# A change to a kernel

A Trainium2 kernel in Tile for eight cores. Each change is traced through the code before it is run; then its result is given, and at the end why.

## The inputs

From the reference program:

~~~python
kernel_name = 'mk_seq_preln_d1_jaxref_r4_7a8758'
~~~

The reference program's inputs, by name, type and shape, before any split over the cores:

~~~text
L0_attn_x_bld: bfloat16 [2, 2048, 256]
L0_attn_Wq: bfloat16 [256, 16, 64]
L0_attn_Wkv_down: bfloat16 [256, 64]
L0_attn_Wk_up: bfloat16 [64, 16, 64]
L0_attn_Wv_up: bfloat16 [64, 16, 64]
L0_attn_Wout: bfloat16 [16, 64, 256]
L0_ffn_router_W: bfloat16 [2, 256, 6]
L0_ffn_router_b: bfloat16 [2, 6]
L0_ffn_gate_bias: bfloat16 [2, 6]
L0_ffn_exp_Wup: bfloat16 [6, 256, 256]
L0_ffn_exp_bup: bfloat16 [6, 256]
L0_ffn_exp_Wg: bfloat16 [6, 256, 256]
L0_ffn_exp_bg: bfloat16 [6, 256]
L0_ffn_exp_Wdown: bfloat16 [6, 256, 256]
L0_ffn_exp_bdown: bfloat16 [6, 256]
L0_ffn_share_Wup: bfloat16 [256, 512]
L0_ffn_share_bup: bfloat16 [512]
L0_ffn_share_Wg: bfloat16 [256, 256]
L0_ffn_share_bg: bfloat16 [256]
L0_ffn_share_Wdown: bfloat16 [256, 256]
L0_ffn_share_bdown: bfloat16 [256]
L0_ffn_norm_w: bfloat16 [2, 256]
~~~

## The kernel

This version passes the check below.

~~~python
import concourse.bass as bass
from concourse import mybir
from concourse.kernels.custom_comms.mesh import tile_mesh_allgather_device
BF = mybir.dt.bfloat16
F = mybir.dt.float32
R = mybir.dt.float32r
H = mybir.dt.float16
AF = mybir.ActivationFunctionType
ALU = mybir.AluOpType
AX = mybir.AxisListType
GROUPS = [list(range(8))]
NE = 6
ET = mybir.EngineType
def input_shard_spec():
    return {"L0_attn_x_bld": ("core_a", None, None)}
def kernel(tc, ins, outs):
    nc = tc.nc
    A = {k.replace("L0_attn_", "").replace("L0_ffn_", ""): v for k, v in ins.items()}
    out = outs[0]
    x = A["x_bld"]
    pid = nc.partition_id()
    jj = pid % 4
    with (
        tc.manual_schedule(engines={ET.PE, ET.Activation, ET.DVE, ET.Pool}),
        tc.sbuf_pool(name="w", bufs=1) as W,
        tc.sbuf_pool(name="wk", bufs=2) as wk,
        tc.sbuf_pool(name="sm", bufs=4) as sm,
        tc.psum_pool(name="ps_f", bufs=2) as ps_f,
    ):
        with (
            tc.sbuf_pool(name="ap", bufs=1) as AP,
            tc.sbuf_pool(name="pp", bufs=4) as ppool,
            tc.psum_pool(name="ps_s", bufs=2) as ps_s,
            tc.psum_pool(name="ps_o", bufs=2) as ps_o,
        ):
            xT = AP.tile([128, 2, 2048], BF, name="xT")
            xt = AP.tile([128, 16, 256], BF, name="xt")
            xtv = x.rearrange("b (k p) d -> b p k d", p=128)
            wqT = AP.tile([128, 8, 256], BF, name="wqT")
            wkv = AP.tile([128, 2, 64], BF, name="wkv")
            wku = AP.tile([64, 1024], BF, name="wku")
            xo = W.tile([128, 4, 256], BF, name="xo")
            xv = x.rearrange("b (t i f) d -> b i t f d", i=128, f=4)
            def load_rows(c):
                nc.sync.dma_start(out=xt[:, 4 * c:4 * c + 4, :], in_=xtv[0, :, 4 * c:4 * c + 4, :])
            def load_cols(c):
                nc.scalar.dma_start_transpose(out=xT[:, :, 512 * c:512 * c + 512], in_=x[0, 512 * c:512 * c + 512, :])
            load_rows(0)
            load_cols(0)
            nc.sync.dma_start(out=wkv[:], in_=A["Wkv_down"].rearrange("(k p) c -> p k c", p=128))
            nc.scalar.dma_start_transpose(out=wqT[:], in_=A["Wq"].rearrange("d h c -> d (h c)"))
            nc.sync.dma_start(out=wku[:], in_=A["Wk_up"].rearrange("c h k -> c (h k)"))
            nc.sync.dma_start(out=xo[:], in_=xv[0, :, :, bass.ds(jj, 1), :].rearrange("i t f d -> i t (f d)"))
            load_rows(1)
            for c in range(1, 4):
                load_cols(c)
            wvu = AP.tile([64, 1024], BF, name="wvu")
            nc.sync.dma_start(out=wvu[:], in_=A["Wv_up"].rearrange("c h k -> c (h k)"))
            wo = AP.tile([128, 8, 256], BF, name="wo")
            nc.sync.dma_start(out=wo[:], in_=A["Wout"].rearrange("(m a) k o -> (a k) m o", a=2))
            load_rows(2)
            load_rows(3)
            wgb = AP.tile([128, 14, 256], BF, name="wgb")
            nc.sync.dma_start(out=wgb[:, 12:14, :], in_=A["share_Wg"].rearrange("(k p) i -> p k i", p=128))
            wupT = AP.tile([128, 2, 1536], BF, name="wupT")
            supT = AP.tile([128, 4, 256], BF, name="supT")
            nc.sync.dma_start_transpose(out=supT[:], in_=A["share_Wup"][:, :])
            ewu = A["exp_Wup"].rearrange("e h i -> (e h) i")
            for c in range(3):
                nc.sync.dma_start(out=wgb[:, 4 * c:4 * c + 4, :], in_=A["exp_Wg"][2 * c:2 * c + 2, :, :].rearrange("e (k p) i -> p (e k) i", p=128))
                nc.sync.dma_start_transpose(out=wupT[:, :, 512 * c:512 * c + 512], in_=ewu[512 * c:512 * c + 512, :])
            rw = AP.tile([128, 2, 2, 6], BF, name="rw")
            nc.sync.dma_start(out=rw[:], in_=A["router_W"].rearrange("j (k p) e -> p j k e", p=128))
            bias_r = AP.tile([30, 128], BF, name="bias_r")
            nc.sync.dma_start(out=bias_r[0:12, :], in_=A["exp_bup"].rearrange("e (f p) -> (e f) p", p=128))
            nc.sync.dma_start(out=bias_r[12:24, :], in_=A["exp_bg"].rearrange("e (f p) -> (e f) p", p=128))
            nc.sync.dma_start(out=bias_r[24:28, :], in_=A["share_bup"].rearrange("(f p) -> f p", p=128))
            nc.sync.dma_start(out=bias_r[28:30, :], in_=A["share_bg"].rearrange("(f p) -> f p", p=128))
            bd = AP.tile([7, 256], BF, name="bd")
            nc.sync.dma_start(out=bd[0:6, :], in_=A["exp_bdown"][:, :])
            nc.sync.dma_start(out=bd[6:7, :], in_=A["share_bdown"].rearrange("(a o) -> a o", a=1))
            rb_b = W.tile([128, 12], BF, name="rb_b")
            nc.sync.dma_start(out=rb_b[:], in_=A["router_b"].rearrange("(a j) e -> a (j e)", a=1).to_broadcast([128, 12]))
            gb_b = W.tile([128, 12], BF, name="gb_b")
            nc.sync.dma_start(out=gb_b[:], in_=A["gate_bias"].rearrange("(a j) e -> a (j e)", a=1).to_broadcast([128, 12]))
            nw = W.tile([128, 512], BF, name="nw")
            nc.sync.dma_start(out=nw[:], in_=A["norm_w"].rearrange("(a j) e -> a (j e)", a=1).to_broadcast([128, 512]))
            wup = W.tile([128, 12, 256], R, name="wup")
            sup = W.tile([128, 2, 512], R, name="sup")
            wgm = W.tile([128, 16, 256], R, name="wgm")
            wd = W.tile([128, 14, 256], R, name="wd")
            def load_ffn(n):
                if n == 0:
                    nc.gpsimd.dma_start(out=sup[:], in_=A["share_Wup"].rearrange("(k p) i -> p k i", p=128))
                elif n == 4:
                    nc.gpsimd.dma_start(out=wd[:, 12:14, :], in_=A["share_Wdown"].rearrange("(k p) i -> p k i", p=128))
                else:
                    dst, nm, e0 = (wup, "exp_Wup", 2 * n - 2) if n < 4 else (wd, "exp_Wdown", 2 * n - 10)
                    nc.gpsimd.dma_start(out=dst[:, 2 * e0:2 * e0 + 4, :], in_=A[nm][e0:e0 + 2, :, :].rearrange("e (k p) i -> p (e k) i", p=128))
            idf = W.tile([128, 128], F, name="idf")
            nc.gpsimd.memset(idf[:], 0.0)
            nc.gpsimd.affine_select(out=idf[:], in_=idf[:], compare_op=ALU.not_equal, fill=1.0, base=0, pattern=[[-1, 128]], channel_multiplier=1)
            idb = AP.tile([128, 128], BF, name="idb")
            idh = W.tile([128, 128], H, name="idh")
            onesm = AP.tile([128, 128], BF, name="onesm")
            nc.vector.memset(onesm[:], 1.0 / 256)
            mhalf = W.tile([128, 4], F, name="mhalf")
            nc.vector.memset(mhalf[:], -0.5)
            bk = AP.tile([128, 8, 128], BF, name="bk")
            nc.vector.memset(bk[:], 0.0)
            nc.vector.tensor_copy(idb[:], idf[:])
            nc.vector.tensor_copy(idh[:], idf[:])
            lat1 = AP.tile([128, 16, 66], BF, name="lat1")
            nc.gpsimd.memset(lat1[:, :, 64:66], 1.0)
            tri = AP.tile([128, 32, 4], BF, name="tri")
            nc.gpsimd.memset(tri[:], 1.0)
            nc.gpsimd.affine_select(out=tri[:].rearrange("p u f -> p (u f)"), in_=tri[:].rearrange("p u f -> p (u f)"), compare_op=ALU.is_ge, fill=0.0, base=0, pattern=[[1, 128]], channel_multiplier=-1)
            mask = AP.tile([128, 32], BF, name="mask")
            nc.gpsimd.tensor_copy(mask[:], tri[:, :, bass.ds(jj, 1)].rearrange("p u f -> p (u f)"))
            pdiag = {}
            for r in (1, 2, 3):
                for k in range(2):
                    pdiag[r, k] = AP.tile([128, 2, 4, 128], BF, name=f"pd{r}_{k}")
            bv = AP.tile([128, 8, 128], BF, name="bv")
            def ff(shape, dt=F):
                return ps_f.tile(shape, dt, tag="ff", name="ff")
            def rsqrt(dst, src, mul, eps, n):
                ve = sm.tile([128, 4], F, tag="ve", name="ve")
                nc.vector.tensor_scalar(ve[:, 0:n], src, mul, eps, op0=ALU.mult, op1=ALU.add)
                nc.gpsimd.tensor_tensor(dst, ve[:, 0:n], mhalf[:, 0:n], op=ALU.pow)
            def stats(mv, src):
                st = sm.tile([128, 6], F, tag="st", name="st")
                nc.vector.bn_stats(st[:], src)
                nc.vector.bn_aggr(mv, st[:])
            qT = AP.tile([128, 4, 8, 128], H, name="qT")
            latT = AP.tile([128, 16, 128], H, name="latT")
            M = AP.tile([128, 2, 8, 128], H, name="M")
            wkc = AP.tile([128, 2, 2, 64], H, name="wkc")
            N = W.tile([128, 8, 256], H, name="N")
            mvo = sm.tile([128, 4, 2], F, tag="mvo", bufs=1, name="mvo")
            rso = sm.tile([128, 4], F, tag="rso", bufs=1, name="rso")
            early = [True]
            def copy2(dst, src):
                (nc.scalar.copy if early[0] else nc.vector.tensor_copy)(dst, src)
            def keys(c):
                mv = sm.tile([128, 4, 2], F, tag="mvk", name="mv")
                rs = sm.tile([128, 4], F, tag="rsk", name="rs")
                for i in range(4):
                    stats(mv[:, i, :], xt[:, 4 * c + i, :])
                    if i == 1:
                        yield
                rsqrt(rs[:], mv[:, :, 1], 1.0, 1e-5, 4)
                yield
                pl = ff([128, 4, 128])
                for i in range(4):
                    kt = 4 * c + i
                    for k in range(2):
                        nc.tensor.matmul(pl[:, i, :], xT[:, k, 128 * kt:128 * kt + 128], wkc[:, k, :, :].rearrange("p d c -> p (d c)"), start=(k == 0), stop=(k == 1))
                yield
                ld = wk.tile([128, 4, 128], H, tag="ld", name="ld")
                nc.vector.tensor_tensor(ld[:], pl[:], rs[:].unsqueeze(2).to_broadcast([128, 4, 128]), op=ALU.mult)
                nc.gpsimd.tensor_copy(lat1[:, 4 * c:4 * c + 4, 0:64], ld[:, :, 0:64])
                yield
                pt = ff([128, 4, 128], H)
                for i in range(4):
                    nc.tensor.transpose(pt[:, i, :], ld[:, i, :], idh[:])
                yield
                copy2(latT[:, 4 * c:4 * c + 4, :], pt[:])
            def q_block(t):
                xn = wk.tile([128, 256], H, tag="xn", name="xn")
                nc.vector.tensor_scalar(xn[:], xo[:, t, :], mvo[:, t, 0:1], rso[:, t:t + 1], op0=ALU.subtract, op1=ALU.mult)
                yield
                pt = ff([128, 2, 128], H)
                for k in range(2):
                    nc.tensor.transpose(pt[:, k, :], xn[:, 128 * k:128 * k + 128], idh[:])
                yield
                xnT = wk.tile([128, 2, 128], H, tag="xnT", name="xnT")
                copy2(xnT[:], pt[:])
                yield
                for q in range(2):
                    pq = ff([128, 4, 128])
                    for m in range(4):
                        for k in range(2):
                            nc.tensor.matmul(pq[:, m, :], M[:, k, 4 * q + m, :], xnT[:, k, :], start=(k == 0), stop=(k == 1))
                    yield
                    (nc.vector.tensor_copy if q == 0 else copy2)(qT[:, t, 4 * q:4 * q + 4, :], pq[:])
            def prep_out():
                nc.gpsimd.memset(bv[:], 0.0)
                pv = ff([128, 8, 64], BF)
                for m in range(8):
                    nc.tensor.transpose(pv[:, m, :], wvu[:, 128 * m:128 * m + 128], idb[0:64, 0:64])
                yield
                nc.vector.tensor_copy(bv[0:64, :, 0:64], pv[0:64, :, :])
                nc.vector.tensor_copy(bv[64:128, :, 64:128], pv[64:128, :, :])
                yield
                for q in range(4):
                    pn = ff([128, 2, 256])
                    for m in range(2):
                        nc.tensor.matmul(pn[:, m, :], bv[:, 2 * q + m, :], wo[:, 2 * q + m, :], start=True, stop=True)
                    yield
                    nc.vector.tensor_copy(N[:, 2 * q:2 * q + 2, :], pn[:])
            rwf = W.tile([128, 2, 2, 6], F, name="rwf")
            biasb = AP.tile([128, 30], BF, name="biasb")
            bias = W.tile([128, 30], F, name="bias")
            bgm = W.tile([128, 8, 2], F, name="bgm")
            bdr = W.tile([7, 256], H, name="bdr")
            iota = W.tile([128, 8], F, name="iota")
            def gblk(u):
                return 2 * u if u < 6 else 12
            def bup_col(u):
                return 2 * u if u < 6 else 24 + 2 * (u - 6)
            def prep_ffn():
                nc.vector.tensor_copy(rwf[:], rw[:])
                nc.gpsimd.iota(iota[:], pattern=[[1, 8]], base=0, channel_multiplier=0, allow_small_or_imprecise_dtypes=True)
                pb = ff([128, 30], BF)
                nc.tensor.transpose(pb[:], bias_r[:], idb[0:30, 0:30])
                nc.vector.tensor_copy(bdr[:], bd[:])
                yield
                nc.vector.tensor_copy(biasb[:], pb[:])
                nc.vector.tensor_copy(bias[:], biasb[:])
                yield
                pm = ff([128, 8, 2])
                for u in range(8):
                    for f in range(2):
                        for k in range(2):
                            c = bup_col(u) + k
                            nc.tensor.matmul(pm[:, u, f:f + 1], wgb[:, gblk(u) + k, 128 * f:128 * f + 128], biasb[:, c:c + 1], start=(k == 0), stop=(k == 1))
                    if u == 3:
                        yield
                yield
                nc.vector.tensor_tensor(bgm[:, 0:6, :], pm[:, 0:6, :], bias[:, 12:24].rearrange("p (u f) -> p u f", f=2), op=ALU.add)
                nc.vector.tensor_tensor(bgm[:, 6:8, :], pm[:, 6:8, :], bias[:, 28:30].unsqueeze(1).to_broadcast([128, 2, 2]), op=ALU.add)
            def merge():
                for u in [6, 7, 0, 1, 2, 3, 4, 5]:
                    pm = ff([128, 2, 256])
                    for hb in range(2):
                        for k in range(2):
                            lhs = wupT[:, k, 256 * u + 128 * hb:256 * u + 128 * hb + 128] if u < 6 else supT[:, 2 * (u - 6) + k, 128 * hb:128 * hb + 128]
                            nc.tensor.matmul(pm[:, hb, :], lhs, wgb[:, gblk(u) + k, :], start=(k == 0), stop=(k == 1))
                        yield
                    nc.vector.tensor_copy(wgm[:, 2 * u:2 * u + 2, :], pm[:])
            x2 = W.tile([128, 4, 256], F, name="x2")
            xf = W.tile([128, 4, 256], F, name="xf")
            xTf = [W.tile([128, 2, 256], F, name=f"xTf{X}") for X in range(2)]
            xTr = [W.tile([128, 2, 256], R, name=f"xTr{X}") for X in range(2)]
            OT = [W.tile([128, 8, 128], H, name=f"OT{i}") for i in range(2)]
            def turn(t):
                X, tb = divmod(t, 2)
                pt = ff([128, 2, 128])
                for k in range(2):
                    nc.tensor.transpose(pt[:, k, :], xf[:, t, 128 * k:128 * k + 128], idf[:])
                yield
                nc.vector.tensor_copy(xTf[X][:, :, 128 * tb:128 * tb + 128], pt[:])
                nc.gpsimd.tensor_copy(xTr[X][:, :, 128 * tb:128 * tb + 128], xTf[X][:, :, 128 * tb:128 * tb + 128])
            steps = []
            for t in range(4):
                order = [4 * t + r for r in range(4)] + list(range(4 * t))
                for g in range(2):
                    for n, kt in enumerate(order):
                        steps.append((t, g, kt, n == 0, n == len(order) - 1))
            S_of, P_of, O_of = {}, {}, {}
            def scores(i):
                t, g, kt, _, _ = steps[i]
                r = max(kt - 4 * t, 0)
                S = ps_s.tile([128, 2, 512], F, tag="S", name="S")
                for b in range(2):
                    nc.tensor.matmul(S[:, b, 0:4 * (128 - 32 * r)], latT[64 * b:64 * b + 64, kt, :], qT[64 * b:64 * b + 64, t, 4 * g:4 * g + 4, 32 * r:128], start=True, stop=True)
                S_of[i] = S
            def expo(i):
                t, g, kt, _, _ = steps[i]
                r = max(kt - 4 * t, 0)
                w = 128 - 32 * r
                S = S_of.pop(i)
                P = pdiag[r, g] if r else ppool.tile([128, 2, 4, 128], BF, tag="P", name="P")
                nc.scalar.activation(P[:, :, :, 32 * r:128], S[:, :, 0:4 * w].rearrange("p b (i q) -> p b i q", q=w), AF.Exp)
                if kt >= 4 * t:
                    strip = P[:].rearrange("p b i q -> p (b i) q")[:, :, 32 * r:32 * r + 32]
                    nc.vector.tensor_tensor(strip, strip, mask[:].unsqueeze(1).to_broadcast([128, 8, 32]), op=ALU.mult)
                P_of[i] = P
            def values(i):
                t, g, kt, first, last = steps[i]
                P = P_of.pop(i)
                for b in range(2):
                    if first:
                        O_of[b] = ps_o.tile([128, 4, 65], F, tag="O", name="O")
                    O = O_of[b]
                    for h in range(4):
                        nc.tensor.matmul(O[:, h, :], P[:, b, h, :], lat1[:, kt, 0:65], start=(first and h == 0), stop=last, skip_group_check=True)
            def epilogue(t, g):
                On = wk.tile([128, 4, 2, 64], H, tag="On", name="On")
                for b in range(2):
                    O = O_of[b]
                    rd = sm.tile([128, 4], F, tag="rd", name="rd")
                    nc.vector.reciprocal(rd[:], O[:, :, 64])
                    nc.vector.tensor_tensor(On[:, :, b, :], O[:, :, 0:64], rd[:].unsqueeze(2).to_broadcast([128, 4, 64]), op=ALU.mult)
                yield
                pt = ff([128, 4, 128], H)
                for i in range(4):
                    nc.tensor.transpose(pt[:, i, :], On[:, i, :, :].rearrange("p b c -> p (b c)"), idh[:])
                yield
                nc.vector.tensor_copy(OT[t % 2][:, 4 * g:4 * g + 4, :], pt[:])
                if g == 0:
                    return
                yield
                pj = ff([128, 256])
                for m in range(8):
                    nc.tensor.matmul(pj[:], OT[t % 2][:, m, :], N[:, m, :], start=(m == 0), stop=(m == 7))
                    if m == 3:
                        yield
                yield
                nc.vector.tensor_tensor(x2[:, t, :], pj[:], xo[:, t, :], op=ALU.add)
                mv = sm.tile([128, 2], F, tag="mvf", name="mv")
                rs = sm.tile([128, 1], F, tag="rsf", name="rs")
                stats(mv[:], x2[:, t, :])
                rsqrt(rs[:], mv[:, 1:2], 1.0, 1e-5, 1)
                yield
                yield
                nc.vector.tensor_scalar(xf[:, t, :], x2[:, t, :], mv[:, 0:1], rs[:, 0:1], op0=ALU.subtract, op1=ALU.mult)
                yield
                yield from turn(t)
            w_of = {}
            def gates(j, X):
                pg = ff([128, 2, 6])
                for tb in range(2):
                    for k in range(2):
                        nc.tensor.matmul(pg[:, tb, :], xTf[X][:, k, 128 * tb:128 * tb + 128], rwf[:, j, k, :], start=(k == 0), stop=(k == 1))
                yield
                gt = sm.tile([128, 2, 6], F, tag="gt", name="gt")
                nc.vector.tensor_tensor(gt[:], pg[:], rb_b[:, 6 * j:6 * j + 6].unsqueeze(1).to_broadcast([128, 2, 6]), op=ALU.add)
                bi = sm.tile([128, 2, 8], F, tag="bi", name="bi")
                nc.vector.memset(bi[:], -3.0e38)
                nc.vector.tensor_tensor(bi[:, :, 0:6], gt[:], gb_b[:, 6 * j:6 * j + 6].unsqueeze(1).to_broadcast([128, 2, 6]), op=ALU.add)
                mx = sm.tile([128, 2, 8], F, tag="mx", name="mx")
                ix = sm.tile([128, 2, 8], mybir.dt.uint32, tag="ix", name="ix")
                for tb in range(2):
                    nc.vector.max(mx[:, tb, :], bi[:, tb, :])
                    nc.vector.max_index(ix[:, tb, :], mx[:, tb, :], bi[:, tb, :])
                yield
                ixf = sm.tile([128, 2, 2], F, tag="ixf", name="ixf")
                nc.vector.tensor_copy(ixf[:], ix[:, :, 0:2])
                sel = sm.tile([128, 2, 2, 6], F, tag="sel", name="sel")
                nc.vector.tensor_tensor(sel[:], iota[:, 0:6].unsqueeze(1).unsqueeze(1).to_broadcast([128, 2, 2, 6]), ixf[:].unsqueeze(3).to_broadcast([128, 2, 2, 6]), op=ALU.is_equal)
                on = sm.tile([128, 2, 6], F, tag="on", name="on")
                nc.vector.tensor_tensor(on[:], sel[:, :, 0, :], sel[:, :, 1, :], op=ALU.add)
                sg = sm.tile([128, 2, 6], F, tag="sg", name="sg")
                nc.vector.tensor_tensor(sg[:], gt[:], on[:], op=ALU.mult)
                G = sm.tile([128, 2], F, tag="G", name="G")
                nc.vector.tensor_reduce(G[:], sg[:], axis=AX.X, op=ALU.add)
                df = sm.tile([128, 2, 6], F, tag="df", name="df")
                nc.vector.scalar_tensor_tensor(df[:], G[:].unsqueeze(2).to_broadcast([128, 2, 6]), -0.5, gt[:], op0=ALU.mult, op1=ALU.add)
                yield
                th = sm.tile([128, 2, 6], F, tag="th", name="th")
                nc.scalar.activation(th[:], df[:], AF.Tanh)
                yield
                nc.vector.tensor_scalar(th[:], th[:], 0.5, 0.5, op0=ALU.mult, op1=ALU.add)
                w8 = sm.tile([128, 2, 8], F, tag="w8", name="w8")
                nc.vector.memset(w8[:, :, 6:8], 2.0)
                nc.vector.tensor_tensor(w8[:, :, 0:6], th[:], on[:], op=ALU.mult)
                yield
                pw = ff([8, 256])
                for tb in range(2):
                    nc.tensor.transpose(pw[:, 128 * tb:128 * tb + 128], w8[:, tb, :], idf[:])
                yield
                wT = sm.tile([8, 256], H, tag="wT", name="wT")
                nc.vector.tensor_copy(wT[:], pw[:])
                wb = wk.tile([128, 6, 256], H, tag="wb", name="wb")
                for e in range(6):
                    nc.sync.dma_start(out=wb[:, e, :], in_=wT[e:e + 1, :].unsqueeze(1).to_broadcast([1, 128, 256]))
                w_of[j, X] = (wT, wb)
            def run(*gens):
                gens = list(gens)
                while gens:
                    for g in list(gens):
                        if next(g, gens) is gens:
                            gens.remove(g)
            def start_keys():
                cm = ff([128, 64])
                for k in range(2):
                    nc.tensor.matmul(cm[:], onesm[:], wkv[:, k, :], start=(k == 0), stop=(k == 1))
                yield
                for k in range(2):
                    for d in range(2):
                        nc.vector.tensor_tensor(wkc[:, k, d, :], wkv[:, k, :], cm[:], op=ALU.subtract)
            def start_q():
                pk = ff([128, 8, 64], BF)
                for m in range(8):
                    nc.tensor.transpose(pk[:, m, :], wku[:, 128 * m:128 * m + 128], idb[0:64, 0:64])
                yield
                nc.vector.tensor_copy(bk[0:64, :, 0:64], pk[0:64, :, :])
                nc.scalar.copy(bk[64:128, :, 64:128], pk[64:128, :, :])
                yield
                for k in range(2):
                    for q in range(2):
                        pm = ff([128, 4, 128])
                        for m in range(4):
                            nc.tensor.matmul(pm[:, m, :], wqT[:, 4 * q + m, 128 * k:128 * k + 128], bk[:, 4 * q + m, :], start=True, stop=True)
                        yield
                        if q == 0:
                            nc.vector.tensor_scalar(M[:, k, 0:4, :], pm[:], 0.125, None, op0=ALU.mult)
                        else:
                            nc.scalar.mul(M[:, k, 4:8, :], pm[:], 0.125)
            def start_own():
                for t in range(4):
                    stats(mvo[:, t, :], xo[:, t, :])
                    if t == 0:
                        rsqrt(rso[:, 0:1], mvo[:, 0:1, 1], 1.0, 1e-5, 1)
                        yield
            kg = keys(0)
            next(kg)
            next(kg)
            run(start_keys())
            sq = start_q()
            next(sq)
            next(kg)
            next(sq)
            stats(mvo[:, 0, :], xo[:, 0, :])
            rsqrt(rso[:, 0:1], mvo[:, 0:1, 1], 1.0, 1e-5, 1)
            next(kg)
            qg = q_block(0)
            next(sq)
            next(qg)
            run(sq, kg, qg)
            for t in range(1, 4):
                stats(mvo[:, t, :], xo[:, t, :])
            rsqrt(rso[:, 1:4], mvo[:, 1:4, 1], 1.0, 1e-5, 3)
            early[0] = False
            for r in (1, 2, 3):
                for k in range(2):
                    nc.gpsimd.memset(pdiag[r, k][:, :, :, 0:32 * r], 0.0)
            live = []
            starts = {0: [lambda: keys(1), lambda: q_block(1)], 4: [prep_out], 8: [lambda: keys(2)], 10: [lambda: q_block(2)],
                      14: [lambda: keys(3)], 16: [lambda: q_block(3)], 22: [prep_ffn], 26: [merge], 50: [lambda: gates(0, 0)]}
            def advance():
                for g in list(live):
                    if next(g, live) is live:
                        live.remove(g)
            scores(0)
            for i, (t, g, kt, first, last) in enumerate(steps):
                expo(i)
                if i + 1 < len(steps):
                    scores(i + 1)
                if i > 0:
                    values(i - 1)
                    if steps[i - 1][4]:
                        live.insert(0, epilogue(*steps[i - 1][0:2]))
                for f in starts.get(i, []):
                    live.append(f())
                advance()
                if 4 <= i and i % 4 == 0 and i // 4 <= 8:
                    load_ffn(i // 4 - 1)
            values(len(steps) - 1)
            live.insert(0, epilogue(3, 1))
            advance()
        with (
            tc.sbuf_pool(name="wf", bufs=2, reuse_waits="tile") as wf,
            tc.psum_pool(name="ps_h", bufs=4, reuse_waits="tile") as ps_h,
            tc.psum_pool(name="ps_g", bufs=2, reuse_waits="tile") as ps_g,
        ):
            aw_of = {0: [], 1: []}
            def new_aw():
                return wf.tile([128, 2, 256], R, tag="aw", bufs=14, name="aw")
            def unit(j, X, u):
                gp = ps_g.tile([128, 2, 256], F, tag="g", name="gp")
                hp = ps_h.tile([128, 2, 256], F, tag="h", name="hp")
                for f in range(2):
                    for k in range(2):
                        nc.tensor.matmul(gp[:, f, :], wgm[:, 2 * u + k, 128 * f:128 * f + 128], xTr[X][:, k, :], start=(k == 0), stop=(k == 1))
                for f in range(2):
                    for k in range(2):
                        up = wup[:, 2 * u + k, 128 * f:128 * f + 128] if u < 6 else sup[:, k, 256 * (u - 6) + 128 * f:256 * (u - 6) + 128 * f + 128]
                        nc.tensor.matmul(hp[:, f, :], up, xTr[X][:, k, :], start=(k == 0), stop=(k == 1))
                s = wf.tile([128, 2, 256], F, tag="s", bufs=3, name="s")
                a = wf.tile([128, 2, 256], F, tag="a", bufs=8, name="a")
                bu = bup_col(u)
                for f in range(2):
                    nc.scalar.activation(s[:, f, :], gp[:, f, :], AF.Silu, bias=bgm[:, u, f:f + 1])
                    nc.vector.scalar_tensor_tensor(a[:, f, :], hp[:, f, :], bias[:, bu + f:bu + f + 1], s[:, f, :], op0=ALU.add, op1=ALU.mult)
                return a
            def up(j, X):
                aws = aw_of[X] = []
                held = []
                def weigh(all_of_them):
                    while held and (all_of_them or (j, X) in w_of):
                        e, a = held.pop(0)
                        aw = new_aw()
                        nc.gpsimd.tensor_tensor(aw[:], a[:], w_of[j, X][1][:, e, :].unsqueeze(1).to_broadcast([128, 2, 256]), op=ALU.mult)
                        aws.append(aw)
                for n, u in enumerate([6, 7, 0, 1, 2, 3, 4, 5]):
                    a = unit(j, X, u)
                    if n == 0:
                        a0 = a
                    elif n == 1:
                        aw = new_aw()
                        nc.gpsimd.tensor_tensor(aw[:], a0[:], a[:], op=ALU.add)
                        aws.append(aw)
                    else:
                        held.append((u, a))
                    weigh(n == 7)
                    yield
            def down(j, X, tb):
                wT = w_of[j, X][0]
                t = 2 * X + tb
                c = slice(128 * tb, 128 * tb + 128)
                pd = ps_h.tile([128, 256], F, tag="h", name="pd")
                nc.tensor.matmul(pd[:], wT[0:7, c], bdr[:], start=True, stop=False)
                for n, u in enumerate([6, 0, 1, 2, 3, 4, 5]):
                    for f in range(2):
                        nc.tensor.matmul(pd[:], aw_of[X][n][:, f, c], wd[:, 2 * u + f, :], start=False, stop=(n == 6 and f == 1))
                y = wf.tile([128, 256], F, tag="y", name="y")
                nc.vector.tensor_tensor(y[:], pd[:], xf[:, t, :], op=ALU.add)
                sq = wf.tile([128, 256], F, tag="sq", name="sq")
                ss = sm.tile([128, 1], F, tag="ss", name="ss")
                nc.scalar.activation(sq[:], y[:], AF.Square, accum_out=ss[:])
                rs = sm.tile([128, 1], F, tag="rms", name="rs")
                rsqrt(rs[:], ss[:], 1.0 / 256, 1e-6, 1)
                nc.vector.scalar_tensor_tensor(xf[:, t, :], y[:], rs[:], nw[:, 256 * j:256 * j + 256], op0=ALU.mult, op1=ALU.mult)
            def finish(t):
                yo = wf.tile([128, 256], BF, tag="yo", name="yo")
                nc.vector.tensor_tensor(yo[:], x2[:, t, :], xf[:, t, :], op=ALU.add)
                every = wf.tile([128, 8, 256], BF, tag="every", name="every")
                tile_mesh_allgather_device(tc, every[:], yo[:], "R p f -> S p R f", replica_groups=GROUPS)
                ov = out.rearrange("b (t i j) d -> t i b j d", i=128, j=4)
                for b in range(2):
                    nc.sync.dma_start(out=ov[t, :, b], in_=every[:, 4 * b:4 * b + 4, :])
            for n, _ in enumerate(up(0, 0)):
                advance()
                advance()
                if n == 5:
                    run(*live)
                    live[:] = [gates(0, 1)]
            for _ in up(0, 1):
                advance()
                advance()
            down(0, 0, 0)
            down(0, 0, 1)
            run(turn(0))
            down(0, 1, 0)
            run(turn(1))
            down(0, 1, 1)
            live.append(gates(1, 0))
            ug = up(1, 0)
            next(ug)
            run(turn(2))
            advance()
            next(ug)
            run(turn(3))
            for _ in ug:
                advance()
                advance()
            live.append(gates(1, 1))
            for _ in up(1, 1):
                advance()
                advance()
            for t in range(4):
                down(1, t // 2, t % 2)
                finish(t)
~~~

## The check

Each version is built for the chip and then run in the instruction-level simulator with its race detector on. The run must end, and the outputs must be finite and agree with the reference within bounds. A version can fail by a data race, a semaphore race, a deadlock, NaN or inf, wrong values, a read of memory that it has not written, or a refusal by the build. The simulator fills memory that was never written with NaN and refuses most reads of bytes that still belong to an earlier tile. Tile gives a tile its slot at its first write; tiles of one tag take their slots in the order in which the code first writes them, while other ready work may be reordered; a deadlock over slots is found when the kernel is built.

## Change 1, to the kernel above

~~~diff
--- before.py
+++ after.py
@@ -44,22 +44,22 @@
             def load_rows(c):
                 nc.sync.dma_start(out=xt[:, 4 * c:4 * c + 4, :], in_=xtv[0, :, 4 * c:4 * c + 4, :])
             def load_cols(c):
-                nc.scalar.dma_start_transpose(out=xT[:, :, 512 * c:512 * c + 512], in_=x[0, 512 * c:512 * c + 512, :])
+                nc.sync.dma_start_transpose(out=xT[:, :, 512 * c:512 * c + 512], in_=x[0, 512 * c:512 * c + 512, :])
+            nc.gpsimd.dma_start(out=wkv[:], in_=A["Wkv_down"].rearrange("(k p) c -> p k c", p=128))
+            nc.gpsimd.dma_start(out=wku[:], in_=A["Wk_up"].rearrange("c h k -> c (h k)"))
+            nc.scalar.dma_start_transpose(out=wqT[:], in_=A["Wq"].rearrange("d h c -> d (h c)"))
             load_rows(0)
+            nc.sync.dma_start(out=xo[:], in_=xv[0, :, :, bass.ds(jj, 1), :].rearrange("i t f d -> i t (f d)"))
             load_cols(0)
-            nc.sync.dma_start(out=wkv[:], in_=A["Wkv_down"].rearrange("(k p) c -> p k c", p=128))
-            nc.scalar.dma_start_transpose(out=wqT[:], in_=A["Wq"].rearrange("d h c -> d (h c)"))
-            nc.sync.dma_start(out=wku[:], in_=A["Wk_up"].rearrange("c h k -> c (h k)"))
-            nc.sync.dma_start(out=xo[:], in_=xv[0, :, :, bass.ds(jj, 1), :].rearrange("i t f d -> i t (f d)"))
             load_rows(1)
-            for c in range(1, 4):
-                load_cols(c)
+            load_cols(1)
             wvu = AP.tile([64, 1024], BF, name="wvu")
             nc.sync.dma_start(out=wvu[:], in_=A["Wv_up"].rearrange("c h k -> c (h k)"))
             wo = AP.tile([128, 8, 256], BF, name="wo")
             nc.sync.dma_start(out=wo[:], in_=A["Wout"].rearrange("(m a) k o -> (a k) m o", a=2))
-            load_rows(2)
-            load_rows(3)
+            for c in (2, 3):
+                load_rows(c)
+                load_cols(c)
             wgb = AP.tile([128, 14, 256], BF, name="wgb")
             nc.sync.dma_start(out=wgb[:, 12:14, :], in_=A["share_Wg"].rearrange("(k p) i -> p k i", p=128))
             wupT = AP.tile([128, 2, 1536], BF, name="wupT")
@@ -103,8 +103,10 @@
             idb = AP.tile([128, 128], BF, name="idb")
             idh = W.tile([128, 128], H, name="idh")
             onesm = AP.tile([128, 128], BF, name="onesm")
+            zz = AP.tile([128, 512], BF, name="zz")
+            nc.vector.memset(zz[:], 0.0)
             nc.vector.memset(onesm[:], 1.0 / 256)
-            mhalf = W.tile([128, 4], F, name="mhalf")
+            mhalf = W.tile([128, 8], F, name="mhalf")
             nc.vector.memset(mhalf[:], -0.5)
             bk = AP.tile([128, 8, 128], BF, name="bk")
             nc.vector.memset(bk[:], 0.0)
@@ -122,7 +124,11 @@
                 for k in range(2):
                     pdiag[r, k] = AP.tile([128, 2, 4, 128], BF, name=f"pd{r}_{k}")
             bv = AP.tile([128, 8, 128], BF, name="bv")
+            held_now = [False]
+            ready = set()
+            holding = {}
             def ff(shape, dt=F):
+                held_now[0] = True
                 return ps_f.tile(shape, dt, tag="ff", name="ff")
             def rsqrt(dst, src, mul, eps, n):
                 ve = sm.tile([128, 4], F, tag="ve", name="ve")
@@ -142,15 +148,21 @@
             early = [True]
             def copy2(dst, src):
                 (nc.scalar.copy if early[0] else nc.vector.tensor_copy)(dst, src)
-            def keys(c):
-                mv = sm.tile([128, 4, 2], F, tag="mvk", name="mv")
-                rs = sm.tile([128, 4], F, tag="rsk", name="rs")
-                for i in range(4):
-                    stats(mv[:, i, :], xt[:, 4 * c + i, :])
-                    if i == 1:
-                        yield
-                rsqrt(rs[:], mv[:, :, 1], 1.0, 1e-5, 4)
-                yield
+            def keys(c, rs=None):
+                if rs is None:
+                    mv = sm.tile([128, 4, 2], F, tag="mvk", name="mv")
+                    rs = sm.tile([128, 4], F, tag="rsk", name="rs")
+                    for i in range(0, 4, 2):
+                        st = [sm.tile([128, 6], F, tag="st", name="st") for _ in range(2)]
+                        for k in range(2):
+                            nc.vector.bn_stats(st[k][:], xt[:, 4 * c + i + k, :])
+                        for k in range(2):
+                            nc.vector.bn_aggr(mv[:, i + k, :], st[k][:])
+                        if i == 0:
+                            yield
+                    rsqrt(rs[:], mv[:, :, 1], 1.0, 1e-5, 4)
+                    rs = rs[:]
+                    yield
                 pl = ff([128, 4, 128])
                 for i in range(4):
                     kt = 4 * c + i
@@ -158,7 +170,7 @@
                         nc.tensor.matmul(pl[:, i, :], xT[:, k, 128 * kt:128 * kt + 128], wkc[:, k, :, :].rearrange("p d c -> p (d c)"), start=(k == 0), stop=(k == 1))
                 yield
                 ld = wk.tile([128, 4, 128], H, tag="ld", name="ld")
-                nc.vector.tensor_tensor(ld[:], pl[:], rs[:].unsqueeze(2).to_broadcast([128, 4, 128]), op=ALU.mult)
+                nc.vector.tensor_tensor(ld[:], pl[:], rs.unsqueeze(2).to_broadcast([128, 4, 128]), op=ALU.mult)
                 nc.gpsimd.tensor_copy(lat1[:, 4 * c:4 * c + 4, 0:64], ld[:, :, 0:64])
                 yield
                 pt = ff([128, 4, 128], H)
@@ -166,9 +178,12 @@
                     nc.tensor.transpose(pt[:, i, :], ld[:, i, :], idh[:])
                 yield
                 copy2(latT[:, 4 * c:4 * c + 4, :], pt[:])
-            def q_block(t):
+                ready.add(("k", c))
+            def q_block(t, mean=None, rstd=None):
+                mean = mvo[:, t, 0:1] if mean is None else mean
+                rstd = rso[:, t:t + 1] if rstd is None else rstd
                 xn = wk.tile([128, 256], H, tag="xn", name="xn")
-                nc.vector.tensor_scalar(xn[:], xo[:, t, :], mvo[:, t, 0:1], rso[:, t:t + 1], op0=ALU.subtract, op1=ALU.mult)
+                nc.vector.tensor_scalar(xn[:], xo[:, t, :], mean, rstd, op0=ALU.subtract, op1=ALU.mult)
                 yield
                 pt = ff([128, 2, 128], H)
                 for k in range(2):
@@ -184,6 +199,7 @@
                             nc.tensor.matmul(pq[:, m, :], M[:, k, 4 * q + m, :], xnT[:, k, :], start=(k == 0), stop=(k == 1))
                     yield
                     (nc.vector.tensor_copy if q == 0 else copy2)(qT[:, t, 4 * q:4 * q + 4, :], pq[:])
+                ready.add(("q", t))
             def prep_out():
                 nc.gpsimd.memset(bv[:], 0.0)
                 pv = ff([128, 8, 64], BF)
@@ -199,6 +215,7 @@
                         nc.tensor.matmul(pn[:, m, :], bv[:, 2 * q + m, :], wo[:, 2 * q + m, :], start=True, stop=True)
                     yield
                     nc.vector.tensor_copy(N[:, 2 * q:2 * q + 2, :], pn[:])
+                ready.add("N")
             rwf = W.tile([128, 2, 2, 6], F, name="rwf")
             biasb = AP.tile([128, 30], BF, name="biasb")
             bias = W.tile([128, 30], F, name="bias")
@@ -227,9 +244,11 @@
                             nc.tensor.matmul(pm[:, u, f:f + 1], wgb[:, gblk(u) + k, 128 * f:128 * f + 128], biasb[:, c:c + 1], start=(k == 0), stop=(k == 1))
                     if u == 3:
                         yield
+                        held_now[0] = True
                 yield
                 nc.vector.tensor_tensor(bgm[:, 0:6, :], pm[:, 0:6, :], bias[:, 12:24].rearrange("p (u f) -> p u f", f=2), op=ALU.add)
                 nc.vector.tensor_tensor(bgm[:, 6:8, :], pm[:, 6:8, :], bias[:, 28:30].unsqueeze(1).to_broadcast([128, 2, 2]), op=ALU.add)
+                ready.add("f")
             def merge():
                 for u in [6, 7, 0, 1, 2, 3, 4, 5]:
                     pm = ff([128, 2, 256])
@@ -238,7 +257,9 @@
                             lhs = wupT[:, k, 256 * u + 128 * hb:256 * u + 128 * hb + 128] if u < 6 else supT[:, 2 * (u - 6) + k, 128 * hb:128 * hb + 128]
                             nc.tensor.matmul(pm[:, hb, :], lhs, wgb[:, gblk(u) + k, :], start=(k == 0), stop=(k == 1))
                         yield
+                        held_now[0] = hb == 0
                     nc.vector.tensor_copy(wgm[:, 2 * u:2 * u + 2, :], pm[:])
+                ready.add("m")
             x2 = W.tile([128, 4, 256], F, name="x2")
             xf = W.tile([128, 4, 256], F, name="xf")
             xTf = [W.tile([128, 2, 256], F, name=f"xTf{X}") for X in range(2)]
@@ -252,6 +273,7 @@
                 yield
                 nc.vector.tensor_copy(xTf[X][:, :, 128 * tb:128 * tb + 128], pt[:])
                 nc.gpsimd.tensor_copy(xTr[X][:, :, 128 * tb:128 * tb + 128], xTf[X][:, :, 128 * tb:128 * tb + 128])
+                ready.add(("x", t))
             steps = []
             for t in range(4):
                 order = [4 * t + r for r in range(4)] + list(range(4 * t))
@@ -302,11 +324,13 @@
                 if g == 0:
                     return
                 yield
+                yield from need("N")
                 pj = ff([128, 256])
                 for m in range(8):
                     nc.tensor.matmul(pj[:], OT[t % 2][:, m, :], N[:, m, :], start=(m == 0), stop=(m == 7))
                     if m == 3:
                         yield
+                        held_now[0] = True
                 yield
                 nc.vector.tensor_tensor(x2[:, t, :], pj[:], xo[:, t, :], op=ALU.add)
                 mv = sm.tile([128, 2], F, tag="mvf", name="mv")
@@ -320,6 +344,8 @@
                 yield from turn(t)
             w_of = {}
             def gates(j, X):
+                if j == 0:
+                    yield from need("f", ("x", 2 * X), ("x", 2 * X + 1))
                 pg = ff([128, 2, 6])
                 for tb in range(2):
                     for k in range(2):
@@ -399,27 +425,44 @@
                             nc.vector.tensor_scalar(M[:, k, 0:4, :], pm[:], 0.125, None, op0=ALU.mult)
                         else:
                             nc.scalar.mul(M[:, k, 4:8, :], pm[:], 0.125)
-            def start_own():
-                for t in range(4):
-                    stats(mvo[:, t, :], xo[:, t, :])
-                    if t == 0:
-                        rsqrt(rso[:, 0:1], mvo[:, 0:1, 1], 1.0, 1e-5, 1)
-                        yield
-            kg = keys(0)
-            next(kg)
-            next(kg)
-            run(start_keys())
+            warm_ps = ps_s.tile([128, 2, 512], F, tag="S", name="S")
+            def warm(n):
+                for _ in range(n):
+                    nc.tensor.matmul(warm_ps[:, 0, :], zz[:, 0:128], zz[:], start=True, stop=True)
+            mv0 = sm.tile([128, 5, 2], F, tag="mv0", bufs=1, name="mv0")
+            rs0 = sm.tile([128, 5], F, tag="rs0", bufs=1, name="rs0")
+            warm(4)
+            st0 = [sm.tile([128, 6], F, tag="st0", bufs=5, name="st") for _ in range(5)]
+            for i in range(4):
+                nc.vector.bn_stats(st0[i][:], xt[:, i, :])
+            sk = start_keys()
+            next(sk)
+            warm(2)
             sq = start_q()
             next(sq)
+            warm(3)
+            next(sq)
+            nc.vector.bn_stats(st0[4][:], xo[:, 0, :])
+            for i in range(5):
+                nc.vector.bn_aggr(mv0[:, i, :], st0[i][:])
+            ve0 = sm.tile([128, 5], F, tag="ve0", bufs=1, name="ve0")
+            nc.vector.tensor_scalar(ve0[:], mv0[:, :, 1], 1.0, 1e-5, op0=ALU.mult, op1=ALU.add)
+            nc.gpsimd.tensor_tensor(rs0[:], ve0[:], mhalf[:, 0:5], op=ALU.pow)
+            next(sk, None)
+            for _ in range(2):
+                next(sq)
+            warm(1)
+            kg = keys(0, rs0[:, 0:4])
             next(kg)
+            qg = q_block(0, mv0[:, 4, 0:1], rs0[:, 4:5])
+            next(qg)
+            next(qg)
             next(sq)
-            stats(mvo[:, 0, :], xo[:, 0, :])
-            rsqrt(rso[:, 0:1], mvo[:, 0:1, 1], 1.0, 1e-5, 1)
             next(kg)
-            qg = q_block(0)
-            next(sq)
             next(qg)
-            run(sq, kg, qg)
+            run(sq)
+            next(kg)
+            run(qg, kg)
             for t in range(1, 4):
                 stats(mvo[:, t, :], xo[:, t, :])
             rsqrt(rso[:, 1:4], mvo[:, 1:4, 1], 1.0, 1e-5, 3)
@@ -430,19 +473,41 @@
             live = []
             starts = {0: [lambda: keys(1), lambda: q_block(1)], 4: [prep_out], 8: [lambda: keys(2)], 10: [lambda: q_block(2)],
                       14: [lambda: keys(3)], 16: [lambda: q_block(3)], 22: [prep_ffn], 26: [merge], 50: [lambda: gates(0, 0)]}
-            def advance():
+            def advance(n=2):
+                done = 0
                 for g in list(live):
-                    if next(g, live) is live:
+                    if done == n:
+                        break
+                    if not holding.get(id(g)) and sum(holding.values()) >= 2:
+                        continue
+                    held_now[0] = False
+                    res = next(g, live)
+                    done += res != "blocked"
+                    if res is live:
                         live.remove(g)
+                        holding.pop(id(g), None)
+                    else:
+                        holding[id(g)] = held_now[0]
+            def until(*what):
+                while not ready.issuperset(what):
+                    advance()
+            def need(*what):
+                while not ready.issuperset(what):
+                    yield "blocked"
+            def flush():
+                while live:
+                    advance()
             scores(0)
             for i, (t, g, kt, first, last) in enumerate(steps):
                 expo(i)
                 if i + 1 < len(steps):
+                    until(("k", steps[i + 1][0]), ("q", steps[i + 1][0]))
                     scores(i + 1)
                 if i > 0:
                     values(i - 1)
                     if steps[i - 1][4]:
                         live.insert(0, epilogue(*steps[i - 1][0:2]))
+                        next(live[0])
                 for f in starts.get(i, []):
                     live.append(f())
                 advance()
@@ -450,7 +515,7 @@
                     load_ffn(i // 4 - 1)
             values(len(steps) - 1)
             live.insert(0, epilogue(3, 1))
-            advance()
+            next(live[0])
         with (
             tc.sbuf_pool(name="wf", bufs=2, reuse_waits="tile") as wf,
             tc.psum_pool(name="ps_h", bufs=4, reuse_waits="tile") as ps_h,
@@ -522,15 +587,16 @@
                 ov = out.rearrange("b (t i j) d -> t i b j d", i=128, j=4)
                 for b in range(2):
                     nc.sync.dma_start(out=ov[t, :, b], in_=every[:, 4 * b:4 * b + 4, :])
+            until("m", "f", ("x", 0), ("x", 1))
             for n, _ in enumerate(up(0, 0)):
                 advance()
                 advance()
-                if n == 5:
-                    run(*live)
-                    live[:] = [gates(0, 1)]
+                if n == 3:
+                    live.append(gates(0, 1))
+            until(("x", 2), ("x", 3))
             for _ in up(0, 1):
                 advance()
-                advance()
+            flush()
             down(0, 0, 0)
             down(0, 0, 1)
             run(turn(0))
@@ -540,17 +606,21 @@
             live.append(gates(1, 0))
             ug = up(1, 0)
             next(ug)
+            advance()
             run(turn(2))
+            next(ug)
             advance()
             next(ug)
+            advance()
             run(turn(3))
+            live.append(gates(1, 1))
             for _ in ug:
                 advance()
-                advance()
-            live.append(gates(1, 1))
             for _ in up(1, 1):
                 advance()
-                advance()
+            flush()
             for t in range(4):
                 down(1, t // 2, t % 2)
-                finish(t)
+                if t:
+                    finish(t - 1)
+            finish(3)
~~~

### Trace

1. The hunks, in order.
 - Loads: the `xT` transposes move from the scalar queue to sync; `wkv` and `wku` move to gpsimd; `xo` comes earlier.
 - Constants: new `zz` [128,512] bf16; `mhalf` grows to 8 columns.
 - Trackers: `held_now`, `ready`, `holding`; `ff` sets the first.
 - `keys` takes an optional `rs` and its stats are paired on tag `st`; `q_block` takes optional mean and rstd.
 - `ready.add` in `keys`, `q_block`, `prep_out`, `prep_ffn`, `merge`, `turn`; `need` in `epilogue` and `gates`.
 - Start-up: new order, `warm_ps` on tag `S`, new tags `mv0`, `rs0`, `st0`, `ve0`.
 - `advance(n=2)`, `until`, `need`, `flush`; each epilogue's first segment runs at insertion.
 - Tail: fewer advances, `gates(0, 1)` and `gates(1, 1)` appended earlier, `finish` one trip late.

2. Loads. The gpsimd copies are bf16 to bf16, without cast or transpose. `wqT` on scalar and `xT` on sync are two transposing streams, which the Trainium skill's DMA page says corrupt each other in flight together. Tile serializes transposes. `wqT` comes first in the code and is the only scalar transpose, so no cycle arises. `load_rows` and `load_cols` still cover c = 0..3.

3. Small operands. `mv0[:, :, 1]` is [128,5], matching `ve0`, `rs0` and `mhalf[:, 0:5]`. `st0` has 5 buffers for 5 tiles. Entry 0 of `mvo` and `rso` is no longer written; is it read? Only `q_block(0)` would, and it receives `mv0[:, 4, 0:1]` and `rs0[:, 4:5]`. The later `stats` and `rsqrt` fill 1..3 for `q_block(1..3)`. `rs = rs[:]` keeps `rs.unsqueeze` valid on both paths.

4. Warm matmuls. The output `warm_ps[:, 0, :]` is 512 fp32, one bank; `zz` is written by the vector memset before. Banks: `ps_f` 2, `ps_s` 2×2, `ps_o` 2, total 8, unchanged. `scores(0)` takes the other `S` slot, and `scores(1)` takes the warm slot after the last `warm(1)`, also on PE. Nothing reads `warm_ps`.

5. Start-up over two `ff` slots, A and B. `cm`=A, `pk`=B. The second `next(sq)` copies `pk` out, and `next(sk, None)` reads `cm`. Next come `pm`(0,0), then its DVE copy to M and `pm`(0,1), then `pl` from `keys(0)`. `qg`'s second segment asks for `pt` while `pm`(0,1) and `pl` are held. Does PE hang? The release of `pm`(0,1) is `nc.scalar.mul(M[:, k, 4:8, :], ...)`, later in the code but on ACT. Before it ACT has only the `bk` copy and the `wqT` DMA, neither needing `pt`. So `pt` gets its slot.

6. Next `pm`(1,0) waits on `pl`, freed by `ld` on DVE. DVE reaches `ld` after `xn` alone, which needs `rs0` from Pool. Then `xnT` on ACT frees `pt`; `run(sq)` does `pm`(1,1) and the ACT mul; `keys`' `pt` and `pq` follow. No earlier item of any queue waits on a later PE item. The yields of `start_q` number 6: two, two, one, and `run(sq)` takes the rest.

7. Names. `need` is defined after `epilogue` and `gates`, but their bodies run only after `scores(0)`, so the closure is filled. `next(g, live)` returns None, "blocked" or `live`, and the tests handle all three. `holding` is popped when a generator finishes, so a reused id carries nothing stale.

8. Does `held_now` undercount? `prep_ffn` and the projection reset it to True after their mid yields. `merge` sets `hb == 0` on resume: True before the second half, False before the copy, then True at the next `ff`. The count is right. A holder always may step, so two holders cannot starve each other.

9. Simulated advances. i=4: `epilogue(0,0)` takes `pt`, `q_block(1)` steps, `keys(1)` is skipped with two holders. i=6: `keys(1)` and `q_block(1)` finish, so `until` at i=7 passes. `prep_out` runs i=7..13; `epilogue(0,1)` blocks on "N" at i=10 and resumes at 14. At i=23 `until(("k",2),("q",2))` performs one extra advance that ends `q_block(2)`. `keys(3)` ends at 25, `q_block(3)` at 30, ahead of i=47.

10. The `AP` pool closes before `until("m", "f", ...)`. Could `merge` still read `wupT` then? `prep_ffn` runs at i=31..35. `merge` has 17 segments, starts at 33 and takes one each trip, ending at i=49. `epilogue(2,0)`, inserted at 36, uses only the other of the two advances. `gates(0, 0)` starts at 50 and ends long before 79. Only `epilogue(3,1)` stays live. Its reads of `O`, in `ps_o`, are done by `next(live[0])` inside the block; the rest uses `wk`, `W`, `sm` and `ps_f`.

11. `w_of` is indexed unconditionally by `weigh(n == 7)`. `epilogue(3,1)` has 9 segments left: 8 advances by n=3, the ninth at n=4, where the same advance starts `gates(0, 1)`. Its 7 segments end by n=7 of `up(0, 0)`, before `up(0, 1)`. `until(("x", 2), ("x", 3))` is satisfied, so `xTr[1]` is written.

12. `gates(1, 0)`: 6 yields, 7 segments. Advances before body n=7 of `up(1, 0)`: after n=0, n=1, n=2, then n=3, 4, 5, 6, which is exactly 7. Could one be skipped? It is first in `live`, and only `gates(1, 1)` can hold a slot beside it, so the sum never reaches 2 while it is not holding. `w_of[1, 0]` is set just in time. `gates(1, 1)` has 5 advances there and 7 more in `up(1, 1)`.

13. Slots in the tail. `run(turn(2))` takes one `ff` while `gates(1, 0)` holds `pg`: two in all. `turn(3)` comes with none held by `gates(1, 0)` (its third segment only does DVE work). The first two `wb` tiles have their readers inside `up(0, 0)` and `up(0, 1)`, traced before the third and fourth are written. `flush()` ends `gates(0, 1)` before `turn(2)` rewrites `xTf[1]`. `aw` keeps 14 live at most.

14. `finish(t - 1)` after `down(1, t)`: `down` writes only `xf[:, t]`, and `finish` reads `x2` and `xf` of its own index. Order 0, 1, 2, 3 is kept, and `finish(3)` closes it.

15. Growth in space is about 1 KiB plus small tiles. The sum of the large tiles is near 180 KiB of roughly 208, so no conflict.

16. Weighing: no fault found. The riskiest new access is `w_of[j, X][1]` in `up(1, 0)` at n=7, met by the seventh `advance()` after n=6. Next is `merge` against the closing of `AP`, settled by its end at i=49. The reordered PE start-up is acyclic because `nc.scalar.mul` sits on ACT. The forecast is a pass, with remaining doubt in the hand-counted scheduling.

Verdict before the run: it passes the check (chance of passing: 87 in 100).

### Result

The version passed the check.

## Why change 1 passed

A near version deadlocked:

~~~text
concourse.bass_interp.DeadlockException: Deadlock detected!
Tile ff_1231 (needed by I-1232, InstMatmult from kernel.py::309) is waiting for a slot of tag 'ff' (without tag= or offset=, a tile's tag is its name) of pool 'ps_f' (bufs=2); all of that tag's slots are held by ff_1175, ff_1199.
If the tiles on a line above must be live at the same time, raise bufs= for their tag or give some of them another tag.
Core 0, ins I-1233, InstMatmult from kernel.py::309 deadlocked waiting for instruction I-1232, InstMatmult from kernel.py::309 to start in instruction I-1233
[cut]
~~~

From that version to this one (the hunks that bear on the fault; 10 others are left out):

~~~diff
--- before.py
+++ after.py
@@ -125,5 +125,9 @@
                     pdiag[r, k] = AP.tile([128, 2, 4, 128], BF, name=f"pd{r}_{k}")
             bv = AP.tile([128, 8, 128], BF, name="bv")
+            held_now = [False]
+            ready = set()
+            holding = {}
             def ff(shape, dt=F):
+                held_now[0] = True
                 return ps_f.tile(shape, dt, tag="ff", name="ff")
             def rsqrt(dst, src, mul, eps, n):
@@ -238,7 +245,9 @@
                     if u == 3:
                         yield
+                        held_now[0] = True
                 yield
                 nc.vector.tensor_tensor(bgm[:, 0:6, :], pm[:, 0:6, :], bias[:, 12:24].rearrange("p (u f) -> p u f", f=2), op=ALU.add)
                 nc.vector.tensor_tensor(bgm[:, 6:8, :], pm[:, 6:8, :], bias[:, 28:30].unsqueeze(1).to_broadcast([128, 2, 2]), op=ALU.add)
+                ready.add("f")
             def merge():
                 for u in [6, 7, 0, 1, 2, 3, 4, 5]:
@@ -249,5 +258,7 @@
                             nc.tensor.matmul(pm[:, hb, :], lhs, wgb[:, gblk(u) + k, :], start=(k == 0), stop=(k == 1))
                         yield
+                        held_now[0] = hb == 0
                     nc.vector.tensor_copy(wgm[:, 2 * u:2 * u + 2, :], pm[:])
+                ready.add("m")
             x2 = W.tile([128, 4, 256], F, name="x2")
             xf = W.tile([128, 4, 256], F, name="xf")
@@ -318,4 +331,5 @@
                     if m == 3:
                         yield
+                        held_now[0] = True
                 yield
                 nc.vector.tensor_tensor(x2[:, t, :], pj[:], xo[:, t, :], op=ALU.add)
@@ -459,11 +475,32 @@
                       14: [lambda: keys(3)], 16: [lambda: q_block(3)], 22: [prep_ffn], 26: [merge], 50: [lambda: gates(0, 0)]}
             def advance(n=2):
-                for g in live[0:n]:
-                    if next(g, live) is live:
+                done = 0
+                for g in list(live):
+                    if done == n:
+                        break
+                    if not holding.get(id(g)) and sum(holding.values()) >= 2:
+                        continue
+                    held_now[0] = False
+                    res = next(g, live)
+                    done += res != "blocked"
+                    if res is live:
                         live.remove(g)
+                        holding.pop(id(g), None)
+                    else:
+                        holding[id(g)] = held_now[0]
+            def until(*what):
+                while not ready.issuperset(what):
+                    advance()
+            def need(*what):
+                while not ready.issuperset(what):
+                    yield "blocked"
+            def flush():
+                while live:
+                    advance()
             scores(0)
             for i, (t, g, kt, first, last) in enumerate(steps):
                 expo(i)
                 if i + 1 < len(steps):
+                    until(("k", steps[i + 1][0]), ("q", steps[i + 1][0]))
                     scores(i + 1)
                 if i > 0:
~~~

The easiest place to break is the two-slot tag `ff` shared by generators that keep a tile across a `yield`. `advance` now skips any generator that holds none once two do: `if not holding.get(id(g)) and sum(holding.values()) >= 2: continue`. `ff` sets `held_now`. `prep_ffn`, `merge` and the `pj` loop set it again after resuming with a tile open.

The near version stepped `live[0:n]`, by position alone, and `live.insert(0, epilogue(...))` could push a holder out of that window. The hunk headers place its line 309 at the epilogue's `nc.tensor.transpose(pt[:, i, :], On...)`. So ff_1231 is that `pt`, a third tile, refused while ff_1175 and ff_1199 hold both slots; I-1233 waits for I-1232 of the same loop. The message does not say what those two are. Likely at least one was open in mid-matmul (`prep_ffn`, `merge` or `pj`), with its remaining matmuls later on PE than the blocked transpose.

The deciding rule is in the message: all slots of the tag are held. That the remaining work lies behind it comes from the code's order. `until` and `need`, which the hunks also add, separately hold back readers whose producer has not been traced; the near version stopped at the slot fault, so its run does not test them.

The trace in hindsight. The forecast was right. Steps 8 and 9 decided it: two holders block newcomers, a holder may step. Recounting confirms i=6, 7 to 13, 14, the one extra advance at 23, 25, 30, 33 and 49. The seven advances before the last body of `up(1, 0)` also hold.

Step 13 is false in "`flush()` ends `gates(0, 1)`": its seventh segment falls at n=7 of `up(0, 0)`, as step 11 counts, so that `flush()` finds `live` empty. The conclusion about `xTf[1]` stands.

Step 15's "near 180 KiB" is given without a sum, but the printed tiles bear it out: `W`, `AP`, `pp` and `wk` come to about 175 KiB a partition. The pass settles space and slot order for the build; it settles nothing about the chip.

To carry over. When generators share a small tile tag and a scheduler steps only some of them, count the tiles held across each `yield`, half-filled accumulations included, and check that no newcomer asks for a slot while every holder's release lies behind that request. The start-up here does ask for a third slot with both held, and passes because `pm`(0,1) is freed on ACT (step 5).
